# A change to a kernel

A Trainium2 kernel in raw Bass. Each change is traced through the code before it is run; then its result is given, and at the end why.

## The inputs

From the reference program:

~~~python
kernel_name = 'mk_xattn_ffn_d1_seqx_r8_e2d1ea'
~~~

The reference program's inputs, by name, type and shape:

~~~text
x: float32 [4, 256, 128]
ctx_768: float32 [4, 1601, 96]
L0_xattn_Wq: float32 [128, 512]
L0_xattn_Wk: float32 [96, 512]
L0_xattn_Wv: float32 [96, 512]
L0_xattn_Wo: float32 [512, 128]
L0_xattn_bo: float32 [128]
L0_ffn_router_w: float32 [128, 8]
L0_ffn_router_b: float32 [8]
L0_ffn_sw1: float32 [128, 256]
L0_ffn_sb1: float32 [256]
L0_ffn_sw2: float32 [256, 128]
L0_ffn_sb2: float32 [128]
L0_ffn_rw1: float32 [8, 128, 256]
L0_ffn_rb1: float32 [8, 256]
L0_ffn_rw2: float32 [8, 256, 128]
L0_ffn_rb2: float32 [8, 128]
~~~

## The kernel

This version passes the check below. Parts that the changes do not touch are left out, as marked.

~~~python
from contextlib import ExitStack
import concourse.bass as bass
from concourse import mybir
P = 128
WARM = 21
REST_1 = 3
TOP = 2
LAG = 3
SLOTS = 7
ALU = mybir.AluOpType
ACT = mybir.ActivationFunctionType
F32 = mybir.dt.float32
F32R = mybir.dt.float32r
AX = mybir.AxisListType
LN_EPS = 1e-5
def key_units(chunks):
    return [list(range(c, min(c + 2, chunks))) for c in range(0, chunks, 2)]
def plan(batches, pairs, chunks, heads_per_pair, tiles, blocks, halves, experts):
    n_units = len(key_units(chunks))
    order = [(b, p) for b in range(batches) for p in range(pairs)]
    n_order = len(order)
    maxima = [[("ring", ("max", b, p, i, t, k)) for k in range(blocks) for t in range(tiles)
               for i in range(heads_per_pair)] for b, p in order]
    couples = [maxima[0][i:i + heads_per_pair] for i in range(0, len(maxima[0]), heads_per_pair)]
    def keys(n):
        if n >= n_order:
            return []
        b, p = order[n]
        return [("ring", ("k", b, p, 0)), ("ring", ("q", b, p))] + [("ring", ("k", b, p, k)) for k in range(1, blocks)]
    first, second = keys(0), keys(1)
    v0 = [("v0", c) for c in range(chunks)]
    pieces = [sum(couples[i:i + 2], []) for i in range(0, len(couples), 2)]
    out = first[:2] + [("wv", 0)] + first[2:3] + [("ctx0", 3)] + pieces[0] + first[3:4] + v0[:2] + pieces[1]
    out += first[4:] + v0[2:4] + [("m", 0)] + pieces[2] + v0[4:6] + pieces[3]
    out += [("shift", order[0])] + [("stats", t) for t in range(1, batches)]
    rest = v0[6:]
    out += rest[:2]
    for i, x in enumerate(second):
        out += [x] + rest[2 + i:3 + i]
    out += rest[2 + len(second):]
    for n, (b, p) in enumerate(order):
        ahead = maxima[n + 1] if n + 1 < n_order else []
        sent = 0 if n == 0 else 3
        ahead = ahead[sent:]
        out += ahead[:3]
        for u in range(n_units):
            out.append(("scores", (b, p, u)))
            out += ahead[2 * u + 3:2 * u + 5]
            if n == n_order - 1 and u in (0, 2):
                out.append((("sums", "spread")[u // 2], order[n - 1]))
            if u == 2 and p == 2 and b:
                out.append(("norm", b - 1))
        if ahead:
            out.append(("shift", order[n + 1]))
        vs = [("ring", ("v", b, c)) for c in range(chunks)] if p == 0 and b else []
        projections = keys(n + 2)
        if 0 < n < n_order - 1:
            out.append(("sums", order[n - 1]))
            projections = projections[:2] + [("spread", order[n - 1])] + projections[2:]
        if vs:
            for i, x in enumerate(projections):
                out += vs[2 * i + 1:2 * i + 3] if i else vs[:3]
                out.append(x)
        else:
            out += projections
        if n == 0:
            out += [("normal", t) for t in range(1, batches)]
        if n == 1:
            out += [("ring", ("xn", 0)), ("ring", ("xn", 1))]
        if b and p == 1:
            out += [("ring", ("y", b - 1)), ("roots", b - 1)]
        if p == 1 and b + 1 < batches:
            out += [("ctx", (b + 1, k)) for k in range(blocks)]
        half, full = b * halves // batches - 1, b and b % (batches // halves) == 0
        if b:
            out += [("ring", ("xt", b - 1))] * (p == 2)
            if full and p == 3:
                out += [("ring", ("router", half)), ("exp", half)]
            if b - 1 and (b - 1) % (batches // halves) == 0:
                out += [("rank", half)] * (p == 0) + [("ring", ("wrow", half))] * (p == 2)
        if n == n_order - 2:
            out += [("w2", e) for e in range(experts)]
        out += [("w1", k) for k, at in enumerate((0, 2, 3)) if n == at]
        if n + 2 < n_order:
            out += maxima[n + 2][:3]
        out.append(("add", (b, p)))
        out += [("values", (b, p, u, j)) for u, unit in enumerate(key_units(chunks)) for j in range(len(unit))]
        if n == n_order - 2:
            out += [("w2_low", e) for e in range(experts)]
    return out
def expert_order(half, experts):
    return [experts] + list(range(experts)) if half == 0 else list(range(experts)) + [experts]
def plan_experts(experts, chunks, halves, last_pair):
    b = last_pair[0]
    last = halves - 1
    per = (experts + 1) * chunks
    parts = [(None,)] * last + [(0, 1)]
    amid = {0: [("sums", last_pair)], 1: [("spread", last_pair)], 2: [("ring", ("y", b))], 5: [("ring", ("xt", b))],
            6: [("ring", ("router", last)), ("exp", last)]}
    behind = {2: [("roots", b)], 3: [("norm", b)], 6: [("rank", last)], 7: [("ring", ("wrow", last))]}
    out, n, waiting, weighted = [], 0, [], []
    for h in range(halves):
        for turn, e in enumerate(expert_order(h, experts)):
            new = list(range(n, n + chunks))
            out += [("first", i) for i in new]
            out += [("weigh", i) for i in new if e < experts]
            if h == 0:
                out += amid.get(turn, [])
            out += [("split", i) for i in weighted]
            weighted = new
            waiting.append(new)
            if len(waiting) > LAG:
                out += [("second", (i, part)) for i in waiting.pop(0) for part in parts[i // per]]
            if h and turn == LAG - 1:
                out.append(("out", (h - 1, None)))
            if h and turn == LAG:
                out.append(("ring", ("back", h - 1, None)))
            if h == 0:
                out += behind.get(turn, [])
            n += chunks
    out += [("split", i) for i in weighted]
    rest = [i for new in waiting for i in new]
    known, newest = rest[:-chunks], rest[-chunks:]
    out += [("second", (i, 0)) for i in known] + [("second", (i, 1)) for i in known[:-chunks]]
    out += [("second", (i, 0)) for i in newest] + [("out", (last, 0))]
    out += [("second", (i, 1)) for i in known[-chunks:]] + [("ring", ("back", last, 0))]
    out += [("second", (i, 1)) for i in newest]
    return out + [("out", (last, 1)), ("ring", ("back", last, 1))]
def build(nc, x, ctxT, Wq, Wk, Wv, Wo, bo, router_w, router_b, sw1, sb1, sw2, sb2, rw1, rb1, rw2, rb2, out):
    B, S, D = x.shape
    C, L = ctxT.shape[1:]
    INNER = Wv.shape[1]
    E, _, H = rw1.shape
    DH = 64
    HEADS = INNER // DH
    PAIRS = HEADS // 2
    T = S // P
    NT = B * T
    FULL = L // P
    REST = L - FULL * P
    CH = FULL + 1
    UNITS = key_units(CH)
    NU = len(UNITS)
    BLOCKS = 4
    BW = -(-L // BLOCKS)
    BW += BW % 2
    SCALE = float(DH) ** -0.5
    NE = E + 1
    HK = H // P
    HALF = 512
    NHALF = B * S // HALF
    TH = HALF // P
    SPREAD_GROUPS = [[range(0, 4), range(4, E)]] + [[range(0, 1), range(1, 4), range(4, E)]] * (NHALF - 1)
    W1_PARTS = (slice(0, PAIRS - 1), slice(PAIRS - 1, PAIRS + 1), slice(PAIRS + 1, NE))
    WLO, W3, W4 = 32, 64, 96
    assert D == P and 2 * DH == P and 0 < REST <= W4
    steps = plan(B, PAIRS, CH, 2, T, BLOCKS, NHALF, NE) + plan_experts(E, HK, NHALF, (B - 1, PAIRS - 1))
    ring_list = [w for kind, w in steps if kind == "ring"]
    ring_no = {w: k for k, w in enumerate(ring_list)}
    sorts = [[w for w in ring_list if w[0] == name] for name in ("v", "back")]
    sorts.append([w for w in ring_list if w[0] not in ("v", "back")])
    nth = {w: k for some in sorts for k, w in enumerate(some)}
    O_BANK = 7
    kinds = [kind for kind, _ in steps]
    ring_banks, ring_last, held, early_last = [], [], {}, {}
    for n, (kind, w) in enumerate(steps):
        if kind == "ring":
            k = len(ring_banks)
            lowest = 2 if n < kinds.index("scores") else 4 if n < kinds.index("first") else 5
            if n > kinds.index("scores") and not early_last:
                early_last.update(held)
            if w[0] == "k" and n > kinds.index("scores"):
                last = (w[1] * PAIRS + w[2] - 1) * NU - 1
                ring_banks.append(2 * ((last - (w[3] < 2)) % 2) + w[3] % 2)
                ring_last.append(None)
                continue
            bank = min(range(lowest, O_BANK), key=lambda i: held.get(i, -1))
            ring_banks.append(bank)
            ring_last.append(held.get(bank))
            held[bank] = k
    LAST_OF_4 = max(k for k, bank in enumerate(ring_banks) if bank == 4)
    hi_no = {w: i for i, w in enumerate(w for w in ring_list if w[0] in ("k", "q"))}
    def quarter(i):
        return slice(i * BW, min((i + 1) * BW, L))
    def unit_no(b, p, u):
        return (b * PAIRS + p) * NU + u
    with ExitStack() as ctx:
        def sb(name, shape, dt=F32):
            return ctx.enter_context(nc.sbuf_tensor(name, shape, dt))
        def sem(name):
            return ctx.enter_context(nc.semaphore(name))
        ident = sb("ident", [P, P])
        x_sb = sb("x_sb", [P, NT, D])
        x1 = x_sb
        xn = sb("xn", [P, NT, D])
        stats = sb("stats", [P, NT, 6])
        mv = sb("mv", [P, NT, 2])
        veps = sb("veps", [P, NT])
        rstd = sb("rstd", [P, NT])
        shift = sb("shift", [P, NT])
        neg_half = sb("neg_half", [P, NT])
# ... lines 202 to 209 left out
        KQ = 2 * L + 4 * S
# ... lines 211 to 217 left out
        w_all = sb("w_all", [P, 2, 2, INNER], F32R)
        (wq_hi, wq_lo), (wk_hi, wk_lo) = ((w_all[0:rows, 0, i], w_all[0:rows, 1, i]) for i, rows in ((0, D), (1, C)))
        ones_r = sb("ones_r", [P, P], F32R)
        shift_rows = sb("shift_rows", [P, 2, S], F32R)
        wo_sb = sb("wo_sb", [P, PAIRS, D])
        maxes = sb("maxes", [P, 2, 2 * T, BLOCKS])
# ... lines 224 to 227 left out
        psum_keys = work[:, 0, :].rearrange("p (a b c) -> p a b c", a=2, b=2)
        ones = sb("ones", [P, DH])
        rden = sb("rden", [P, 2, T])
        inverse = sb("inverse", [P, S])
        repeated = sb("repeated", [P, T, 2, DH])
        oT = work[:, 1, :].rearrange("p (a b c) -> p a b c", a=2, b=PAIRS)
        bo_sb = sb("bo_sb", [P, D])
# ... lines 235 to 261 left out
        HID = (B * PAIRS * NU - NU) % SLOTS
        hid = probs[:, HID:HID + 2].rearrange("p a b c -> p (a b) c")
        HIDW = (HID + 2) % SLOTS
        hid_w = probs[:, HIDW:HIDW + 4].rearrange("p a b c -> p (a b) c")
        SPLITS = KQ // HALF
        hid_hi, hid_lo = (t[:, 0:SPLITS * HALF].rearrange("p (n c) -> p n c", c=HALF) for t in (kq_hi, kq_lo))
        def w2_lo(e):
            per = L // (HK * D)
            t = (ctxT_hi_all, ctxT_lo_all)[e // per]
            return t[:, B % 2, e % per * HK * D:(e % per + 1) * HK * D].rearrange("p (k d) -> p k d", k=HK)
        ps = ctx.enter_context(nc.psum_tensor("ps", [P, 8, 512], F32))
        def score_banks(n):
            return ps[:, 2 * (n % 2):2 * (n % 2) + 2, :]
        def ring(k):
            return ps[:, ring_banks[k], :]
        lexp_bank, chosen_bank = (ps[:, O_BANK, i * TH * E:(i + 1) * TH * E].rearrange("p (t e) -> p t e", e=E)
                                  for i in range(2))
        def routing(w):
            return (lexp_bank, chosen_bank) if w == NHALF - 1 else (lexp[:], chosen[:])
        o_bank = ps[:, O_BANK, 0:S]
        sums_bank = ps[:, O_BANK, S:2 * S]
        HID_BANKS = (0, 1, 2, 4)
        HB = len(HID_BANKS)
        def hid_bank(n):
            return ps[:, HID_BANKS[n % HB], :]
        def spread_weights(h, e):
            if h == 0 and e < 4:
                return raw[:, e * HALF:(e + 1) * HALF]
            return v_sb[:, 4 + e if h else e - 4, :]
        def spread_group(h, e):
            return [group for group in SPREAD_GROUPS[h] if e in group][0]
        def out_bank(h, part):
            return ps[:, 3, :] if part is None else ps[:, (O_BANK, 3)[part], 0:S]
        def tokens(h, part):
            return slice(h * HALF, (h + 1) * HALF) if part is None else slice(h * HALF + part * S, h * HALF + part * S + S)
        ctx_hi_ready, ctx_lo_ready = sem("ctx_hi_ready"), sem("ctx_lo_ready")
        wv_hi_ready, w2_hi_ready = sem("wv_hi_ready"), sem("w2_hi_ready")
# ... lines 299 to 304 left out
        s_wo, s_bias, s_w1, s_w2 = sem("loaded_wo"), sem("loaded_bias"), sem("loaded_w1"), sem("loaded_w2")
        s_shift = [sem(f"shifted_{pair}") for pair in range(B * PAIRS)]
        s_rw, s_b2, s_bo = sem("loaded_router"), sem("loaded_b2"), sem("loaded_bo")
        bo_added, b2_split = sem("bo_added"), sem("b2_split")
# ... lines 309 to 337 left out
        rows_dram = nc.dram_tensor("weight_rows", (NHALF, E, HALF), F32, kind="Internal").ap()
# ... lines 339 to 342 left out
        def sums_done(b, p):
            return sums_taken, b * PAIRS + p + 1
        def taken(w):
            if w[0] == "v":
                return v_taken, nth[w] + 1
            if w[0] == "back":
                return out_ready, nth[w] + 1
            return ring_taken, nth[w] + 1
        def twice(rows):
            return rows.rearrange("p t (a r) -> p t a r", r=W3)
        def activations(n):
            return hid[:, n % 4, :] if items[n][1] == E else hid_w[:, n % 8, :]
        def key_parts(w):
            pair, k = w[1] * PAIRS + w[2], ring_no[w]
            if w[0] == "q":
                return q_hi[:, pair % 4, :], q_lo[:, pair % 4, :], ring(k)[:, 0:S]
            cs = quarter(w[3])
            first = cs.start - min(cs.start, L - BW)
            return k_hi[:, pair % 2, cs], k_lo[:, pair % 2, cs], ring(k)[:, first:first + cs.stop - cs.start]
        block = ctx.enter_context(nc.Block())
        items = [(h, e, k) for h in range(NHALF) for e in expert_order(h, E) for k in range(HK)]
        NI = len(items)
        LAST_LO = NI - 2 * HK
# ... lines 366 to 369 left out
        LAST_UNIT = B * PAIRS * NU
        LAST_PAIR = (B - 1, PAIRS - 1)
        HID_UNITS = LAST_UNIT - NU + 2
        HID_SUMS = (B * PAIRS - 1) * (NU - 1) + HID_UNITS - (LAST_UNIT - NU) - 1
        assert HID + 2 <= SLOTS and HIDW + 4 <= SLOTS and (HID_UNITS - 1) % SLOTS == HID + 1
        def adds(pair, u):
            return "dve" if u == NU - 1 or pair == B * PAIRS - 1 else "pool"
# ... lines 377 to 396 left out
        def _(sp):
            xv = x_sb[:].rearrange("p (b j) d -> p b (j d)", j=T)
            xd = x.rearrange("b (p j) d -> p b (j d)", j=T)
            def spread_rows(h, i):
                group = SPREAD_GROUPS[h][i]
                for e in group:
                    sp.dma_start(spread_weights(h, e), rows_dram[h][e:e + 1, :].to_broadcast([P, HALF])
                                 ).then_inc(s_spread[h, group], 16)
            def keep_rows(h):
                sp.wait_ge(w_rows_ready, h + 1)
                sp.dma_start(rows_dram[h], w_rows).then_inc(s_rows[h], 16)
                sp.wait_ge(s_rows[h], 16)
            def load_ctx(b):
                if b:
                    sp.wait_ge(ctx_lo_ready, BLOCKS * b)
                for i in range(1 if b else BLOCKS):
                    cs = slice(0, L) if b else quarter(i)
                    sp.dma_start(ctx_raw[:, cs], ctxT[b][:, cs]).then_inc(s_ctx[b] if b else s_ctx0[i], 16)
            sp.dma_start(xv[:, 0:1], xd[:, 0:1]).then_inc(s_x0, 16)
            sp.dma_start(wk_sb[:, 0:P], Wk[:, 0:P]).then_inc(s_wqk, 16)
            sp.dma_start(wq_sb[:, 0:P], Wq[:, 0:P]).then_inc(s_wqk, 16)
            load_ctx(0)
            sp.dma_start(wv_sb, Wv).then_inc(s_wv, 16)
            sp.dma_start(wk_sb[:, P:INNER], Wk[:, P:INNER]).then_inc(s_wqk1, 16)
            sp.dma_start(wq_sb[:, P:INNER], Wq[:, P:INNER]).then_inc(s_wqk1, 16)
            sp.dma_start(xv[:, 1:B], xd[:, 1:B]).then_inc(s_x, 16)
            sp.dma_start(w1_sb[:, 0:E], rw1.rearrange("e d h -> d e h")).then_inc(s_w1, 16)
            sp.dma_start(w1_sb[:, E], sw1).then_inc(s_w1, 16)
            sp.dma_start(rw_sb[:], router_w).then_inc(s_rw, 16)
            sp.dma_start(rb_sb[:], router_b.rearrange("(o e) -> o e", o=1).to_broadcast([P, E])).then_inc(s_rw, 16)
            sp.dma_start(bias_rows[0:E * HK], rb1.rearrange("e (k p) -> (e k) p", p=P)).then_inc(s_bias, 16)
            sp.dma_start(bias_rows[E * HK:NE * HK], sb1.rearrange("(k p) -> k p", p=P)).then_inc(s_bias, 16)
            sp.dma_start(bo_sb[:], bo.rearrange("(o d) -> o d", o=1).to_broadcast([P, D])).then_inc(s_bo, 16)
            sp.dma_start(wo_sb[:], Wo.rearrange("(c p) d -> p c d", p=P)).then_inc(s_wo, 16)
            load_ctx(1)
            sp.wait_ge(pool_done, 4)
            sp.dma_start(b2_rows[0:E], rb2).then_inc(s_b2, 16)
            sp.dma_start(b2_rows[WLO:WLO + E], rb2).then_inc(s_b2, 16)
            sp.dma_start(b2_rows[W3:W3 + E], rb2).then_inc(s_b2, 16)
            for r in (0, W3):
                sp.dma_start(b2_rows[r + E:r + E + 1], sb2.rearrange("(o d) -> o d", o=1)).then_inc(s_b2, 16)
            n = 0
            for kind, w in steps:
                if kind == "shift":
                    b, p = w
                    pair = b * PAIRS + p
                    sp.wait_ge(max_ready, pair + 1)
                    if pair == 0:
                        sp.wait_ge(consts_ready, 2)
                    if pair >= 2:
                        sp.wait_ge(scores_ready, (pair - 1) * NU)
                    for i in range(2):
                        row = shift_rows[DH * i:DH * i + 1, p % 2, :].bitcast(F32)
                        for t in range(T):
                            j = i * T + t
                            sp.dma_start(row[:, t * P:(t + 1) * P], neg_row[:, p % 2, j:j + 1].bitcast(F32),
                                         allow_slow_non_contiguous=True).then_inc(s_shift[pair], 16)
                if kind == "scores" and w[1:] == (2, 0) and w[0] + 2 < B:
                    load_ctx(w[0] + 2)
                if kind == "scores" and w == (B - 2, 2, 0):
                    sp.wait_ge(ctx_lo_ready, BLOCKS * B)
                    sp.dma_start(w2_sb[:, 0:E], rw2.rearrange("e (k p) d -> p e k d", p=P)).then_inc(s_w2, 16)
                    sp.dma_start(w2_sb[:, E], sw2.rearrange("(k p) d -> p k d", p=P)).then_inc(s_w2, 16)
                if kind == "scores" and w == LAST_PAIR + (0,):
                    keep_rows(0)
                    sp.wait_ge(w2_split, NE)
                    spread_rows(0, 0)
                if kind == "first" and w == 0:
                    sp.wait_ge(values_done, LAST_UNIT)
                    spread_rows(0, 1)
                if kind == "ring" and w == ("wrow", NHALF - 1):
                    keep_rows(NHALF - 1)
                    for i in range(len(SPREAD_GROUPS[NHALF - 1])):
                        spread_rows(NHALF - 1, i)
                if kind == "ring" and w[0] == "back":
                    n += 1
                    sp.wait_ge(out_ready, n)
                    t = tokens(*w[1:])
                    b0, b1 = t.start // S, t.stop // S
                    sp.dma_start(out[b0:b1].rearrange("b (p j) d -> p b (j d)", j=T),
                                 out_sb[:, b0 * T:b1 * T, :].rearrange("p (b j) d -> p b (j d)", j=T)
                                 ).then_inc(s_out, 16)
            sp.wait_ge(s_out, 16 * n)
        @block.gpsimd
        def _(pool):
            g = nc.gpsimd
            done = [0]
            def own(ins):
                done[0] += 1
                ins.then_inc(pool_done, 1)
            def then_own(ins):
                own(ins)
                pool.wait_ge(pool_done, done[0])
            def inverse_roots(tiles, round_no):
                pool.wait_ge(var_ready, round_no)
                if round_no == 1:
                    g.tensor_tensor(rstd[:, tiles], veps[:, tiles], neg_half[:, tiles], ALU.pow).then_inc(rstd_ready, 1)
                    return
                then_own(g.tensor_scalar(veps[:, tiles], mv[:, tiles, 1], LN_EPS, None, ALU.add))
                then_own(g.tensor_tensor(rstd[:, tiles], veps[:, tiles], neg_half[:, tiles], ALU.pow))
                then_own(g.tensor_tensor(shift[:, tiles], mv[:, tiles, 0], rstd[:, tiles], ALU.mult))
                g.tensor_scalar(shift[:, tiles], shift[:, tiles], -1.0, None, ALU.mult).then_inc(rstd_ready, 1)
# ... lines 499 to 503 left out
            own(g.memset(b2_rows[:], 0.0))
            then_own(g.memset(shift_rows[:].bitcast(F32), 0.0))
            g.memset(ones_r[:].bitcast(F32), 1.0).then_inc(consts_ready, 1)
            inverse_roots(slice(0, T), 1)
            def low_part(b, i):
                pool.wait_ge(ctx_hi_ready, BLOCKS * b + i + 1)
                cs = quarter(i)
                g.tensor_tensor(ctxT_lo[:, b % 2, cs], ctx_raw[:, cs], ctxT_hi[0:C, b % 2, cs].bitcast(F32),
                                ALU.subtract).then_inc(ctx_lo_ready, 1)
# ... lines 513 to 537 left out
            def added(b, p):
                pool.wait_ge(summed, (b * PAIRS + p + 1) * (NU - 1))
            for kind, w in steps:
# ... lines 541 to 543 left out
                if kind == "w1" and w == 1:
                    added(0, 2)
                    pool.wait_ge(xn_ready, B - 1)
                    pool.wait_ge(s_bo, 16)
                    g.tensor_tensor(x_sb[:], x_sb[:], bo_sb[:].unsqueeze(1).to_broadcast([P, NT, D]), ALU.add
                                    ).then_inc(bo_added, 1)
                if kind == "scores" and w == (1, 2, NU - 1):
# ... lines 551 to 569 left out
                if kind == "stats" and w == B - 1:
                    inverse_roots(slice(T, NT), B)
                if kind == "roots":
                    inverse_roots(slice(w * T, w * T + T), B + w + 1)
                if kind == "split":
                    if w >= LAST_LO:
# ... lines 576 to 584 left out
        def _(act):
            def high_part(b, i):
                act.wait_ge(s_ctx[b] if b else s_ctx0[i], 16)
                if b >= 2:
                    act.wait_ge(scores_ready, unit_no(b - 1, 0, 0))
                cs = quarter(i)
                nc.scalar.copy(ctxT_hi[0:C, b % 2, cs], ctx_raw[:, cs]).then_inc(ctx_hi_ready, 1)
            def normal(src, tiles, round_no):
                act.wait_ge(rstd_ready, round_no)
                for t in tiles:
                    ins = nc.scalar.activation(xn[:, t, :], src[:, t, :], ACT.Identity, bias=shift[:, t:t + 1],
                                               scale=rstd[:, t:t + 1])
                ins.then_inc(xn_ready, 1)
# ... lines 598 to 605 left out
            for kind, w in steps:
# ... lines 607 to 621 left out
                elif kind == "sums":
                    pair = w[0] * PAIRS + w[1]
                    act.wait_ge(rden_ready, pair + 1)
                    if pair:
                        act.wait_ge(spread_filled, pair)
                    nc.scalar.copy(repeated[:], rden[:].rearrange("p h t -> p t h").unsqueeze(3)
                                   .to_broadcast([P, T, 2, DH])).then_inc(repeated_ready, 1)
                elif kind == "spread":
                    pair = w[0] * PAIRS + w[1]
# ... lines 631 to 640 left out
                elif kind == "ring" and w[0] == "v":
                    b, c = w[1:]
                    rows = P if c < FULL else REST
                    act.wait_ge(ring_filled, ring_no[w] + 1)
                    act.wait_ge(values_done, unit_no(b - 1, PAIRS - 1, c // 2) + 1)
                    nc.scalar.copy(v_sb[0:rows, c, :], ring(ring_no[w])[0:rows, :]).then_inc(v_taken, 1)
                elif kind == "w2":
                    if w == 0:
# ... lines 649 to 651 left out
                elif kind == "v0":
                    rows = P if w < FULL else REST
                    act.wait_ge(v0_filled, w + 1)
                    nc.scalar.copy(v_sb[0:rows, w, :], ps[0:rows, w % 2, :]).then_inc(v0_taken, 1)
                elif kind == "scores":
                    n, u = unit_no(*w), w[2]
# ... lines 658 to 693 left out
        def _(dve):
            v = nc.vector
            count = [0]
            def then_own(ins):
                count[0] += 1
                ins.then_inc(dve_done, 1)
                dve.wait_ge(dve_done, count[0])
            def halves(hi, lo, src, signal):
                then_own(v.tensor_copy(hi, src))
                v.tensor_tensor(lo, src, hi.bitcast(F32), ALU.subtract).then_inc(signal, 1)
            def moments(src, tiles):
                for t in tiles:
                    ins = v.bn_stats(stats[:, t, :], src[:, t, :])
                then_own(ins)
                for t in tiles:
                    ins = v.bn_aggr(mv[:, t, :], stats[:, t, :])
                return ins
            def quotient(b, p):
                pair = b * PAIRS + p
                dve.wait_ge(inverse_ready, pair + 1)
                if (b, p) in ((0, 0), (0, 2), (1, 0)):
                    dve.wait_ge(w1_split, ((0, 0), (0, 2), (1, 0)).index((b, p)) + 1)
                v.tensor_tensor(oT[:, b % 2, p, :], o_bank, inverse[:], ALU.mult).then_inc(sums_taken, 1)
            def mark_best(w):
                dve.wait_ge(logit_ready, w + 1)
                for t in range(TH):
                    ins = v.max(top8[:, t, :], logit[:, t, 0:E])
                then_own(ins)
                then_own(v.memset(top8[:, :, TOP:8], 1.0))
                for t in range(TH):
                    ins = v.match_replace(low[:, t, 0:E + 8 - TOP], top8[:, t, :], logit[:, t, 0:E + 8 - TOP], 1.0)
                then_own(ins)
                then_own(v.tensor_scalar(mask[:], low[:, :, 0:E], 0.5, None, ALU.is_gt))
            dve.wait_ge(s_x0, 16)
            then_own(moments(x_sb, range(T)))
            v.tensor_scalar(veps[:, 0:T], mv[:, 0:T, 1], LN_EPS, None, ALU.add).then_inc(var_ready, 1)
            dve.wait_ge(rstd_ready, 1)
            for t in range(T):
                ins = v.tensor_scalar(xn[:, t, :], x_sb[:, t, :], mv[:, t, 0:1], rstd[:, t:t + 1],
                                      ALU.subtract, ALU.mult)
            ins.then_inc(xn0_ready, 1)
            dve.wait_ge(w0_hi_ready, 2)
            v.tensor_tensor(wq_lo[:, 0:P], wq_sb[:, 0:P], wq_hi[:, 0:P].bitcast(F32), ALU.subtract).then_inc(wq0_ready, 1)
            dve.wait_ge(first_ready, 1)
            v.tensor_tensor(xnT_lo[:, 0:S], ps[:, 7, 0:S], xnT_hi[:, 0:S].bitcast(F32), ALU.subtract
                            ).then_inc(setup_taken, 1)
            for kind, w in steps:
                if kind == "scores" and w[2] < NU - 1 and adds(w[0] * PAIRS + w[1], w[2]) == "dve":
                    add_probabilities(v, dve, then_own, w)
                if kind == "add":
                    add_probabilities(v, dve, then_own, (w[0], w[1], NU - 1))
                if kind == "sums":
                    dve.wait_ge(sums_filled, w[0] * PAIRS + w[1] + 1)
                    v.reciprocal(rden[:].rearrange("p h t -> p (h t)"), sums_bank[:, 0:2 * T]).then_inc(rden_ready, 1)
                if kind == "spread":
                    quotient(*w)
                if kind == "ring" and w[0] != "v":
                    k = ring_no[w]
                    src = ring(k)
                    dve.wait_ge(ring_filled, k + 1)
                    b = w[1]
                    if w[0] == "xn":
                        t0 = T + 4 * b
                        t1 = min(t0 + 4, NT)
                        if b == 1:
                            v.tensor_copy(biasT[:], src[:, P * (t1 - t0):P * (t1 - t0) + NE * HK]
                                          ).then_inc(s_bias_turned, 1)
                        halves(xnT_hi[:, t0 * P:t1 * P], xnT_lo[:, t0 * P:t1 * P], src[:, 0:(t1 - t0) * P], ring_taken)
                    elif w[0] in ("k", "q"):
                        dve.wait_ge(kq_hi_ready, hi_no[w] + 1)
                        hi, lo, src = key_parts(w)
                        v.tensor_tensor(lo, src, hi.bitcast(F32), ALU.subtract).then_inc(ring_taken, 1)
                    elif w[0] == "max":
                        _, b, p, i, t, blk = w
                        v.tensor_reduce(maxes[:, p % 2, i * T + t, blk:blk + 1], src[:, 0:BW], AX.X,
                                        ALU.max).then_inc(ring_taken, 1)
                        if (i, t, blk) == (1, T - 1, BLOCKS - 1):
                            dve.wait_ge(*taken(w))
                            pair = b * PAIRS + p
                            if pair >= 2:
                                dve.wait_ge(s_shift[pair - 2], 64)
                            v.tensor_reduce(neg_row[:, p % 2, :], maxes[:, p % 2, :, :], AX.X, ALU.max, negate=True
                                            ).then_inc(max_ready, 1)
                    elif w[0] == "y":
                        dve.wait_ge(bo_added, 1)
                        tiles = range(b * T, (b + 1) * T)
                        v.tensor_tensor(x1[:, b * T:(b + 1) * T, :], src[:, 0:T * D].rearrange("p (t d) -> p t d", t=T),
                                        x_sb[:, b * T:(b + 1) * T, :], ALU.add).then_inc(ring_taken, 1)
                        dve.wait_ge(*taken(w))
                        moments(x1, tiles).then_inc(var_ready, 1)
                    elif w[0] == "xt":
                        halves(xnT_hi[:, b * S:(b + 1) * S], xnT_lo[:, b * S:(b + 1) * S], src[:, 0:S], ring_taken)
                    elif w[0] == "router":
                        if b == 0:
                            dve.wait_ge(s_rw, 32)
                        lg = logit[:, :, 0:E]
                        if b == 0:
                            dve.wait_ge(consts_ready, 3)
                            dve.wait_ge(s_rw, 32)
                        v.tensor_tensor(lg, src[:, 0:TH * E].rearrange("p (t e) -> p t e", e=E),
                                        rb_sb[:].unsqueeze(1).to_broadcast([P, TH, E]), ALU.add).then_inc(ring_taken, 1)
                        dve.wait_ge(*taken(w))
                        then_own(v.tensor_reduce(neg_lmax[:], lg, AX.X, ALU.max, negate=True))
                        v.tensor_tensor(lg, lg, neg_lmax[:].unsqueeze(2).to_broadcast([P, TH, E]), ALU.add
                                        ).then_inc(logit_ready, 1)
                        if b == NHALF - 1:
                            mark_best(b)
                    elif w[0] == "back":
                        t = tokens(*w[1:])
                        t0, t1 = t.start // P, t.stop // P
                        v.tensor_tensor(out_sb[:, t0:t1, :], src[:, 0:(t1 - t0) * P].rearrange("p (t d) -> p t d", d=D),
                                        x1[:, t0:t1, :], ALU.add).then_inc(out_ready, 1)
                    elif w[0] == "wrow":
                        if b:
                            dve.wait_ge(s_rows[b - 1], 16)
                        v.tensor_copy(w_rows, src[W4:W4 + E, :]).then_inc(w_rows_ready, 1)
                        dve.wait_ge(w_rows_ready, b + 1)
                        cols = slice(b * HALF, (b + 1) * HALF)
                        then_own(v.tensor_copy(wT[:, cols], src))
                        v.tensor_tensor(wT[WLO:WLO + E, cols], src[WLO:WLO + E, :], wT[WLO:WLO + E, cols].bitcast(F32),
                                        ALU.subtract).then_inc(ring_taken, 1)
                elif kind == "rank":
                    le, ch = routing(w)
                    if w < NHALF - 1:
                        mark_best(w)
                    dve.wait_ge(lexp_ready, w + 1)
# ... lines 820 to 824 left out
                    wr = wrow[:, w * TH:(w + 1) * TH, :].rearrange("p t (a r) -> p t a r", r=WLO)[:, :, :, 0:E]
                    v.tensor_tensor(wr, ch.unsqueeze(2).to_broadcast([P, TH, P // WLO, E]),
                                    rsum[:].unsqueeze(2).unsqueeze(3).to_broadcast([P, TH, P // WLO, E]), ALU.mult
                                    ).then_inc(w_ready, 1)
                elif kind == "stats":
                    dve.wait_ge(s_x, 16)
                    moments(x_sb, range(w * T, w * T + T)).then_inc(var_ready, 1)
                elif kind == "weigh":
                    n, (h, e, k) = w, items[w]
                    dve.wait_ge(hid_ready, n + 1)
                    group = spread_group(h, e)
                    dve.wait_ge(s_spread[h, group], 16 * len(group))
                    if weighed[n] == 1:
                        dve.wait_ge(values_done, LAST_UNIT)
# ... lines 839 to 860 left out
        def _(pe):
            mm, turn = nc.tensor.matmul, nc.tensor.transpose
            idr = ident[:]
            def three(dst, a_hi, a_lo, b_hi, b_lo, start=True, stop=True):
                mm(dst, a_hi, b_hi, start=start, stop=False)
                mm(dst, a_hi, b_lo, start=False, stop=False)
                return mm(dst, a_lo, b_hi, start=False, stop=stop)
            def keep_awake(n):
                for _ in range(n):
                    mm(ps[0:DH, 4, 0:DH], ones[:], ones[:], start=True, stop=True)
            pe.wait_ge(pool_done, 1)
            keep_awake(WARM)
# ... lines 873 to 878 left out
            def ring_free(k):
                if ring_last[k] is not None:
                    pe.wait_ge(*taken(ring_list[ring_last[k]]))
            def row_sums(b, p):
                pair = b * PAIRS + p
                pe.wait_ge(summed, (pair + 1) * (NU - 1))
                for j in range(2 * T):
                    i, t = divmod(j, T)
                    ins = mm(sums_bank[:, j:j + 1], psum_keys[:, pair % 2, i, t * P:(t + 1) * P], ones[:, 0:1],
                             start=True, stop=True)
                ins.then_inc(sums_filled, 1)
            def spread_inverses(b, p):
                pe.wait_ge(repeated_ready, b * PAIRS + p + 1)
                for t in range(T):
                    ins = mm(sums_bank[:, t * P:(t + 1) * P], repeated[:, t].rearrange("p h c -> p (h c)"), idr,
                             start=True, stop=True)
                ins.then_inc(spread_filled, 1)
            for kind, w in steps:
# ... lines 897 to 900 left out
                if kind == "ring":
# ... lines 902 to 915 left out
                    elif w[0] == "q":
                        cols, q = slice(w[2] * P, (w[2] + 1) * P), slice(b * S, (b + 1) * S)
                        if w[2] == 0:
                            pe.wait_ge(*(taken(("xn", 1)) if b else (setup_taken, 1)))
# ... lines 920 to 922 left out
                    elif w[0] == "k":
                        cols, first = slice(w[2] * P, (w[2] + 1) * P), min(w[3] * BW, L - BW)
                        if (b, w[3]) == (0, 0):
                            pe.wait_ge(*((w_rest_ready, 1) if w[2] else (w0_ready, 1)))
                        pe.wait_ge(ctx_lo_ready, BLOCKS * b + w[3] + 1)
                        pair = b * PAIRS + w[2]
                        if pair >= 2:
                            pe.wait_ge(probs_ready, (pair - 1) * NU - (w[3] < 2))
                        ks = slice(first, first + BW)
                        ins = three(dst[:, 0:BW], wk_hi[:, cols], wk_lo[:, cols], ctxT_hi[:, b % 2, ks],
                                    ctxT_lo[:, b % 2, ks])
                    elif w[0] == "v":
                        c = w[2]
                        rows = P if c < FULL else REST
                        pe.wait_ge(ctx_lo_ready, BLOCKS * (b + 1))
                        ks = slice(c * P, c * P + rows)
                        ins = three(dst[0:rows, :], ctxT_hi[0:C, b % 2, ks], ctxT_lo[:, b % 2, ks], wv_hi[:], wv_lo[:])
                    elif w[0] == "max":
                        _, b, p, i, t, blk = w
                        k0 = min(blk * BW, L - BW)
                        pair, rows = b * PAIRS + p, slice(DH * i, DH * i + DH)
                        pe.wait_ge(kq_hi_ready, max(hi_no["q", b, p], hi_no["k", b, p, blk]) + 1)
                        ins = mm(dst[:, 0:BW], q_hi[rows, pair % 4, t * P:(t + 1) * P],
                                 k_hi[rows, pair % 2, k0:k0 + BW], start=True, stop=True)
                    elif w[0] == "y":
                        pe.wait_ge(*sums_done(b, PAIRS - 1))
                        pe.wait_ge(s_wo, 16)
                        for t in range(T):
                            for c in range(PAIRS):
                                ins = mm(dst[:, t * D:(t + 1) * D], oT[:, b % 2, c, t * P:(t + 1) * P], wo_sb[:, c, :],
                                         start=(c == 0), stop=(c == PAIRS - 1))
                    elif w[0] == "xt":
                        pe.wait_ge(xn_ready, B + b)
                        for t in range(T):
                            ins = turn(dst[:, t * P:(t + 1) * P], xn[:, b * T + t, :], idr)
                    elif w[0] == "router":
                        pe.wait_ge(w_split, 2)
                        pe.wait_ge(*taken(("xt", (b + 1) * B // NHALF - 1)))
                        for t in range(TH):
                            q = slice((b * TH + t) * P, (b * TH + t + 1) * P)
                            ins = three(dst[:, t * E:(t + 1) * E], xnT_hi[:, q], xnT_lo[:, q], rw_hi[:], rw_lo[:])
                    elif w[0] == "wrow":
                        pe.wait_ge(w_ready, b + 1)
                        for t in range(TH):
                            ins = turn(dst[:, t * P:(t + 1) * P], wrow[:, b * TH + t, :], idr)
                    elif w[0] == "back":
                        h, part = w[1:]
                        pe.wait_ge(outT_taken, h + 1 + (part or 0))
                        q = tokens(h, part)
                        for t in range(q.start // P, q.stop // P):
                            ins = turn(dst[:, t * P - q.start:(t + 1) * P - q.start], outT[:, t * P:(t + 1) * P], idr)
                    ins.then_inc(ring_filled, 1)
                elif kind == "scores":
                    b, p, u = w
                    n, pair = unit_no(*w), b * PAIRS + p
                    if n == 0:
                        pe.wait_ge(consts_ready, 2)
                        pe.wait_ge(v0_taken, CH)
                    if n == 1:
                        for bank in (2, 3):
                            pe.wait_ge(*taken(ring_list[early_last[bank]]))
                    if u == 0:
                        following = (b * PAIRS + p + 1) // PAIRS, (p + 1) % PAIRS
                        pe.wait_ge(*taken(("k",) + ((b, p) if pair in (0, B * PAIRS - 1) else following) + (BLOCKS - 1,)))
                        pe.wait_ge(s_shift[pair], 64)
                    if n >= 2:
                        pe.wait_ge(probs_ready, n - 1)
                    banks = score_banks(n)
                    rows, n_c = (REST, 1) if u == NU - 1 else (P, 2)
                    for h in (1, 0):
                        dims = slice(DH * h, DH * h + DH)
                        mm(banks[0:rows, h, 0:n_c * S].rearrange("p (j s) -> p j s", j=n_c), ones_r[dims, 0:rows],
                           shift_rows[dims, p % 2, :].unsqueeze(1).to_broadcast([DH, n_c, S]), start=True, stop=False)
                    for j, c in enumerate(UNITS[u]):
                        ks = slice(c * P, c * P + rows)
                        hi, lo = k_hi[:, pair % 2, ks], k_lo[:, pair % 2, ks]
                        factors = ((hi, q_hi[:, pair % 4, :]), (hi, q_lo[:, pair % 4, :]), (lo, q_hi[:, pair % 4, :]))
                        for i, (keys, queries) in enumerate(factors):
                            for h in (1, 0):
                                dims = slice(DH * h, DH * h + DH)
                                ins = mm(banks[0:rows, h, j * S:(j + 1) * S], keys[dims], queries[dims],
                                         start=False,
                                         stop=(i == len(factors) - 1 and j == n_c - 1))
                    ins.then_inc(scores_ready, 1)
                elif kind == "values":
                    b, p, u, j = w
                    n, pair, c = unit_no(b, p, u), b * PAIRS + p, UNITS[u][j]
                    if j == 0:
                        pe.wait_ge(probs_ready, n + 1)
                        if u == 0 and pair:
                            pe.wait_ge(*sums_done(*divmod(pair - 1, PAIRS)))
                    rows = P if c < FULL else REST
                    if p == 0 and b:
                        pe.wait_ge(*taken(("v", b, c)))
                    for i in range(2):
                        h = 2 * p + i
                        ins = mm(o_bank[DH * i:DH * (i + 1), :], v_sb[0:rows, c, h * DH:(h + 1) * DH],
                                 probs[0:rows, n % SLOTS, i, j * S:(j + 1) * S], start=(c == 0), stop=(c == CH - 1))
                    if c == UNITS[u][-1]:
                        ins.then_inc(values_done, 1)
                elif kind == "v0":
                    c = w
                    rows = P if c < FULL else REST
                    pe.wait_ge(ctx_lo_ready, (c * P + rows - 1) // BW + 1)
                    if c == 0:
                        pe.wait_ge(w_split, 1)
                    if c >= 2:
                        pe.wait_ge(v0_taken, c - 1)
                    ks = slice(c * P, c * P + rows)
                    three(ps[0:rows, c % 2, :], ctxT_hi[0:C, 0, ks], ctxT_lo[:, 0, ks], wv_hi[:], wv_lo[:]
                          ).then_inc(v0_filled, 1)
                elif kind == "first":
                    n, (h, e, k) = w, items[w]
                    if n == 0:
                        pe.wait_ge(probs_ready, B * PAIRS * NU)
                        pe.wait_ge(w1_split, 2)
                    if n == HID_BANKS.index(4):
                        pe.wait_ge(*taken(ring_list[LAST_OF_4]))
                    if n >= HB:
                        if items[n - HB][1] == E:
                            pe.wait_ge(hid_ready, n - HB + 1)
                        else:
                            pe.wait_ge(hidw_ready, weighed[n - HB])
                    pe.wait_ge(*taken(("xt", (h + 1) * B // NHALF - 1)))
                    q = slice(h * HALF, (h + 1) * HALF)
                    ks = slice(k * P, (k + 1) * P)
                    three(hid_bank(n), w1_hi[:, e, ks], w1_lo[:, e, ks], xnT_hi[:, q], xnT_lo[:, q]
                          ).then_inc(h_ready, 1)
                elif kind == "second":
# ... lines 1052 to 1055 left out
                    if n % per == 0:
# ... lines 1057 to 1061 left out
                        pe.wait_ge(*taken(("wrow", h)))
                        mm(acc, b2_parts[:], wT[:, q], start=True, stop=False)
                    pe.wait_ge(hid_lo_ready, n + 1)
                    cols = slice(q.start - h * HALF, q.stop - h * HALF)
                    ins = three(acc, w2_hi[:, e, k, :], w2_lo(e)[:, k, :], hid_hi[:, n % SPLITS, cols],
                                hid_lo[:, n % SPLITS, cols], start=False, stop=(n % per == per - 1))
                    if part != 0:
                        ins.then_inc(w2_done, 1)
                    elif n == NI - 1:
                        ins.then_inc(acc_done, 1)
_INS = ["x", "ctx_T", "L0_xattn_Wq", "L0_xattn_Wk", "L0_xattn_Wv", "L0_xattn_Wo", "L0_xattn_bo",
        "L0_ffn_router_w", "L0_ffn_router_b", "L0_ffn_sw1", "L0_ffn_sb1", "L0_ffn_sw2", "L0_ffn_sb2",
        "L0_ffn_rw1", "L0_ffn_rb1", "L0_ffn_rw2", "L0_ffn_rb2"]
def kernel(**inputs):
# ... lines 1076 to 1078 left out
    from concourse.bass_utils import run_bass_kernel_spmd as _run
    nc = _bacc.Bacc("TRN2", target_bir_lowering=False, num_devices=1)
    arrays, args = {}, []
    given = dict(inputs)
    given["ctx_T"] = _np.transpose(inputs["ctx_768"], (0, 2, 1))
    for name in _INS:
        a = _np.ascontiguousarray(given[name])
        arrays[f"in_{name}_dram"] = a
        args.append(nc.dram_tensor(f"in_{name}_dram", a.shape, _mybir.dt.from_np(a.dtype), kind="ExternalInput").ap())
    shape = inputs["x"].shape
    out = nc.dram_tensor("out_0_dram", shape, _mybir.dt.from_np(_np.dtype("float32")), kind="ExternalOutput").ap()
# ... lines 1090 to 1093 left out
~~~

## The check

Each version is built for the chip and then run in the instruction-level simulator with its race detector on. The run must end, and the outputs must be finite and agree with the reference within bounds. A version can fail by a data race, a semaphore race, a deadlock, NaN or inf, wrong values, a read of memory that it has not written, or a refusal by the build. The simulator fills memory that was never written with NaN and refuses most reads of bytes that still belong to an earlier tile.

## Change 1, to the kernel above

~~~diff
--- before.py
+++ after.py
@@ -153,6 +153,7 @@
     SPREAD_GROUPS = [[range(0, 4), range(4, E)]] + [[range(0, 1), range(1, 4), range(4, E)]] * (NHALF - 1)
     W1_PARTS = (slice(0, PAIRS - 1), slice(PAIRS - 1, PAIRS + 1), slice(PAIRS + 1, NE))
     WLO, W3, W4 = 32, 64, 96
+    ROWS = 32
     assert D == P and 2 * DH == P and 0 < REST <= W4
     steps = plan(B, PAIRS, CH, 2, T, BLOCKS, NHALF, NE) + plan_experts(E, HK, NHALF, (B - 1, PAIRS - 1))
     ring_list = [w for kind, w in steps if kind == "ring"]
@@ -445,10 +446,10 @@
                         sp.wait_ge(consts_ready, 2)
                     if pair >= 2:
                         sp.wait_ge(scores_ready, (pair - 1) * NU)
-                    for i in range(2):
-                        row = shift_rows[DH * i:DH * i + 1, p % 2, :].bitcast(F32)
+                    for r in range(4):
+                        row = shift_rows[ROWS * r:ROWS * r + 1, p % 2, :].bitcast(F32)
                         for t in range(T):
-                            j = i * T + t
+                            j = r // 2 * T + t
                             sp.dma_start(row[:, t * P:(t + 1) * P], neg_row[:, p % 2, j:j + 1].bitcast(F32),
                                          allow_slow_non_contiguous=True).then_inc(s_shift[pair], 16)
                 if kind == "scores" and w[1:] == (2, 0) and w[0] + 2 < B:
@@ -771,7 +772,7 @@
                             dve.wait_ge(*taken(w))
                             pair = b * PAIRS + p
                             if pair >= 2:
-                                dve.wait_ge(s_shift[pair - 2], 64)
+                                dve.wait_ge(s_shift[pair - 2], 128)
                             v.tensor_reduce(neg_row[:, p % 2, :], maxes[:, p % 2, :, :], AX.X, ALU.max, negate=True
                                             ).then_inc(max_ready, 1)
                     elif w[0] == "y":
@@ -984,15 +985,16 @@
                     if u == 0:
                         following = (b * PAIRS + p + 1) // PAIRS, (p + 1) % PAIRS
                         pe.wait_ge(*taken(("k",) + ((b, p) if pair in (0, B * PAIRS - 1) else following) + (BLOCKS - 1,)))
-                        pe.wait_ge(s_shift[pair], 64)
+                        pe.wait_ge(s_shift[pair], 128)
                     if n >= 2:
                         pe.wait_ge(probs_ready, n - 1)
                     banks = score_banks(n)
                     rows, n_c = (REST, 1) if u == NU - 1 else (P, 2)
-                    for h in (1, 0):
-                        dims = slice(DH * h, DH * h + DH)
-                        mm(banks[0:rows, h, 0:n_c * S].rearrange("p (j s) -> p j s", j=n_c), ones_r[dims, 0:rows],
-                           shift_rows[dims, p % 2, :].unsqueeze(1).to_broadcast([DH, n_c, S]), start=True, stop=False)
+                    for j in range(n_c):
+                        for h in (1, 0):
+                            at = DH * h + ROWS * j
+                            mm(banks[0:rows, h, j * S:(j + 1) * S], ones_r[at:at + ROWS, 0:rows],
+                               shift_rows[at:at + ROWS, p % 2, :], start=True, stop=False, tile_position=(at, 0))
                     for j, c in enumerate(UNITS[u]):
                         ks = slice(c * P, c * P + rows)
                         hi, lo = k_hi[:, pair % 2, ks], k_lo[:, pair % 2, ks]
@@ -1002,7 +1004,7 @@
                                 dims = slice(DH * h, DH * h + DH)
                                 ins = mm(banks[0:rows, h, j * S:(j + 1) * S], keys[dims], queries[dims],
                                          start=False,
-                                         stop=(i == len(factors) - 1 and j == n_c - 1))
+                                         stop=(i == len(factors) - 1))
                     ins.then_inc(scores_ready, 1)
                 elif kind == "values":
                     b, p, u, j = w
~~~

### Trace

1. The hunks, in order.
 - Hunk 1 adds the constant `ROWS = 32`.
 - Hunk 2 (SP queue) writes each negated maximum into rows 0, 32, 64 and 96 of `shift_rows` instead of rows 0 and 64. More DMAs increment `s_shift[pair]`.
 - Hunk 3 (VectorE) raises the wait before `neg_row` is rewritten from 64 to 128.
 - Hunk 4 (TensorE) raises the wait before a pair's first scores to 128. It also replaces one 64-row shift matmul per head, covering both chunks, by one 32-row matmul per head and chunk, each with `start=True` and an explicit `tile_position`. It touches PSUM banks 0 to 3 through `score_banks(n)`.
 - Hunk 5 makes `stop` true at the last factor of each chunk rather than only at the unit's last matmul.

2. Sizes. The old count of 64 came from `for i in range(2)` times T DMAs times 16, so T = 2 and S = 2 * 128 = 256. `o_bank` takes columns 0:S and `sums_bank` S:2*S of a 512-column bank, which agrees. A full unit with n_c = 2 therefore fills 512 fp32 per head, which is exactly one bank of 2 KiB. The last unit has n_c = 1 and fills half.

3. Do the semaphore values balance? The new loops issue 4 * 2 = 8 DMAs of +16, giving 128 on `s_shift[pair]`. Each pair has its own semaphore, `s_shift = [sem(f"shifted_{pair}") ...]`. Both printed waits ask for 128, the full total, so no partial count is mistaken for completion. Counts balance.

4. Does each row get the right head? `j = r // 2 * T + t`: r = 0 gives j = 0, 1; r = 1 gives j = 0, 1; r = 2 and r = 3 give j = 2, 3. Rows 0 and 32 hold head 0, rows 64 and 96 hold head 1. The matmul takes `at = DH * h + ROWS * j`: head 0 uses 0 and 32, head 1 uses 64 and 96. The mapping is right.

5. Are the other rows of a 32-row strip zero, and written before use? `then_own(g.memset(shift_rows[:].bitcast(F32), 0.0))` clears all 128 partitions and the pool waits for it before the `ones_r` memset that increments `consts_ready`. SP waits `consts_ready` at 2 at pair 0, and TensorE waits the same at n = 0. A strip is one shift row plus 31 zero rows, contracted with 32 ones, so the product is the shift itself. No unwritten bytes are read.

6. Can rows 32 and 96 be overwritten while an earlier pair still reads them? For pair 2, SP waits `scores_ready` at (2 - 1) * NU, so all units of pairs 0 are finished; pair 2 uses slot p % 2 = 0, the slot of pair 0. For pair 1 the slot differs. `neg_row` is likewise protected by the 128 wait on pair - 2. The write-after-read is closed by those two lines.

7. Are the operands legal? Lhs `ones_r[at:at + 32, 0:rows]` and rhs `shift_rows[at:at + 32, p % 2, :]` start at the same partition, one of 0, 32, 64, 96. The output starts at partition 0, so (at, 0) matches what the Trainium skill requires of a tile position: row from the SBUF start, column from the PSUM start. The moving width is 256. The shape rules hold.

8. Do the two `start=True` matmuls of one head disturb each other? For unit 0 (n = 0, banks 0 and 1), the issue order is:
 - j = 0, h = 1: bank 1, columns 0:256, rows 64:96, start.
 - j = 0, h = 0: bank 0, columns 0:256, rows 0:32, start.
 - j = 1, h = 1: bank 1, columns 256:512, rows 96:128, start.
 - j = 1, h = 0: bank 0, columns 256:512, rows 32:64, start.
 The Trainium skill's PSUM page states that a `first_mm` matmul clears the written bits over the whole 2 KiB bank in the quadrants it writes, data left in place. All four write partitions 0:128. The third therefore clears the bits of bank 1's columns 0:256, and the fourth those of bank 0's. After them only columns 256:512 have bits set.

9. What do the factors then do? The first factor for j = 0 is (hi, q_hi), issued as `mm(banks[0:rows, h, j * S:(j + 1) * S], keys[dims], queries[dims], start=False, ...)` into columns 0:256. With the bits clear it overwrites: the shift there is replaced by hi·q_hi. It sets the bits, so (hi, q_lo) and (lo, q_hi) add. Columns 0:256 end as the raw score; columns 256:512 end as score plus shift. The old single matmul over `n_c * S` columns set all 512 bits with one start.

10. A middle unit and the last. A middle unit, for instance n = 3 on banks 2 and 3, repeats the same four starts with the same loss. The unit u = NU - 1 has n_c = 1, one start per bank, and keeps its shift. Within one softmax, then, the even chunks of full units lack the subtracted maximum and the odd chunks and the tail have it. The exponent lines in the activation code are left out, but the denominator cannot cancel the mismatch, because the missing shift is a factor on only part of the keys.

11. Does hunk 5 matter to this? The skill says `last_mm` has no observable effect, so the extra stops do not restore the bits.

12. Could row tiles collide? The j = 0 and j = 1 starts of one head come from row tiles 64 and 96 (or 0 and 32) into the same bank and quadrants, with no wait between. The skill says different row tiles must not access one bank at once, and measured an error for it on hardware. The old code kept each head on one row tile per bank. This is a second real hazard; whether the simulator, which sees both on one in-order queue, reports it is not settled by the printed lines.

13. Finite or not? The even chunks exponentiate a score without its maximum removed. Overflow would need a scaled score near 88, with queries drawn from layer-normalised x and a scale of 1/8. The input magnitudes are not printed, so infinity is possible but less likely than finite, wrongly weighted attention.

14. Weighing. The lost shift in columns 0:256 of every full unit is certain on every schedule. The row-tile conflict depends on overlap in time and on the detector. The semaphores, DMA rows and operand shapes hold. The forecast is finite outputs that disagree with the reference, with a PSUM bank conflict report and an overflow as the lesser possibilities.

Verdict before the run: it gives wrong values (chance of passing: 5 in 100).

### Result

The version failed with a data race.

~~~text
PsumBankConflict: PSUM bank conflict (core 0): PE WRITE(ps) and the earlier PE WRITE(ps) both use PSUM bank 1, partitions 0-31, and nothing orders them: the earlier instruction is PE instruction #115 and engine PE is only synchronized with PE instructions through #111. PSUM collision: two Tensor Engine matmuls from different row tiles (stationary operands at SBUF partitions 64 and 96, tiling mode 32x128) write the same PSUM bank quadrant (partitions 0-127 and 0-127) without ordering. The PE array runs different row tiles of one tiling mode concurrently; on trn2 this is NRT error 1004 (PSUM_COLLISION) at 4 or more fp32 columns per matmul and silently wrong sums at 1-2 columns.
Prior Instruction I-3344 :  PE Matmult wait:S[shifted_0]>=128 out=[dt.float32@ps_set+512:[[4096, 128], [1, 256]]] in=[dt.float32r@shift_rows_set+32768:[[512, 32], [1, 256]], dt.float32r@ones_r_set+8192:[[128, 32], [1, 128]]] start_tensor_calc=True stop_tensor_calc=False tile_size=(32, 128) tile_position=(64, 0) 
Current Instruction I-3346 :  PE Matmult out=[dt.float32@ps_set+768:[[4096, 128], [1, 256]]] in=[dt.float32r@shift_rows_set+49152:[[512, 32], [1, 256]], dt.float32r@ones_r_set+12288:[[128, 32], [1, 128]]] start_tensor_calc=True stop_tensor_calc=False tile_size=(32, 128) tile_position=(96, 0) 
~~~

## Trying a fix

Step 12 names this fault: I-3344 (tile 64, columns 0:256) and I-3346 (tile 96, from `ps_set+768`) write bank 1 unordered. Steps 8 and 9 name the second start's lost shift. Each bank needs one row tile, one start and one closing stop; alternating strips by unit keeps all four.

~~~diff
--- before.py
+++ after.py
@@ -993,7 +993,7 @@
                     for j in range(n_c):
                         for h in (1, 0):
-                            at = DH * h + ROWS * j
+                            at = DH * h + ROWS * (n % 2)
                             mm(banks[0:rows, h, j * S:(j + 1) * S], ones_r[at:at + ROWS, 0:rows],
-                               shift_rows[at:at + ROWS, p % 2, :], start=True, stop=False, tile_position=(at, 0))
+                               shift_rows[at:at + ROWS, p % 2, :], start=(j == 0), stop=False, tile_position=(at, 0))
                     for j, c in enumerate(UNITS[u]):
                         ks = slice(c * P, c * P + rows)
@@ -1005,5 +1005,5 @@
                                 ins = mm(banks[0:rows, h, j * S:(j + 1) * S], keys[dims], queries[dims],
                                          start=False,
-                                         stop=(i == len(factors) - 1))
+                                         stop=(i == len(factors) - 1 and j == n_c - 1))
                     ins.then_inc(scores_ready, 1)
                 elif kind == "values":
~~~

Both shifts of a head now share a row tile, so queue order suffices. The first start clears the bank's bits; the second shift overwrites columns 256:512 and leaves 0:256 intact, so all factors add. Semaphore totals stay at 128. The remaining risks are the move from 32-row to 64-row tiles in one bank and a start=False write into columns not yet written. Both look smaller than the two faults closed, so a pass is likely. Chance of passing: 84 in 100.

The patched version passed the check.

The patch cures both faults: within a unit the shift matmuls of each bank come from one row tile, and only the first has `start=True`. The factor matmuls still write that bank from 64-row tiles after the 32-row shift tile. The check reported nothing there, but its message speaks of row tiles of one tiling mode, so the pass does not settle that mix for a chip. The patched version was not run on a chip. It gives up separate row tiles for a head's two chunks. "Each bank needs one row tile" is too strong, since ordered tiles may share a bank. "one start" is too strong as well: a start clears bits and not data, so on a chip a second start on other columns does no harm once the first columns have had their last addition. "one closing stop" is no need on a chip: `last_mm` has no observable effect there, and no run tested the restored `stop` alone.

## Why change 1 failed

The Trainium skill's PSUM page decides the case: different row tiles may not access one bank at the same time, and software must order them. TensorE issue order does not. Before the change, one shift matmul per head filled the bank from a single row tile. A chip would be harmed too: the skill gives error 1004 at 4 or more columns. The second fault's rule is that page's zero region: a later start clears the whole bank's bits in the quadrants it writes.

The trace in hindsight. Step 12 found the exact pair of tiles but left open whether it would be reported, because both sit "on one in-order queue". The skill's PSUM page says that different row tiles need software synchronisation, and the check's race detector was on.

Step 14 then ranked the conflict below the lost shift, as something that "depends on overlap in time and on the detector". The collision comes in the first scores unit, at the third new matmul, before any output can be compared, so it is met first.

The lost shift of steps 8 to 10 follows from the zero-region rule but was never seen in a run, since the conflict stopped the failing version first. The patched version removes it together with the conflict through `start=(j == 0)`, so its pass does not show either fault alone. The counts 64 and 128 recount correctly.

To carry over. When a matmul is split into smaller row tiles, check whether two tiles of one tiling mode at different SBUF start partitions write the same quadrant of one PSUM bank without a wait or an explicit drain; TensorE queue order does not order them, and here the conflict was reported before any output was compared. Check also whether a second `start=True` clears the first one's bits in that bank while matmuls have still to add to the first one's columns.
